# A change to a kernel

A Trainium2 kernel in Tile for eight cores. Each change is traced through the code before it is run; then its result is given, and at the end why.

## The inputs

From the reference program:

~~~python
kernel_name = 'mk_conv_seq_d1_conv_nchw256_4bc06a'
_drawn_inputs = setup_float32
def setup_float32(seed: int = 0):
    np.random.seed(seed)
    _w = jnp.asarray
    def _rec_inputs():
        import jax
        import jax.numpy as jnp
        _gk = jax.random.key(0)
        x = 7.22e-05 + 1 * jax.random.normal(jax.random.fold_in(_gk, 1), (32, 256, 32, 32), jnp.float32)
        return x
    x = _rec_inputs()
    def _L0_conv_setup():
        import jax, jax.numpy as jnp
        import numpy as np
        T_FRAME = 8
        BN_EPS = 1e-05
        def _conv1x1(x_flat, w, b):
            return jnp.einsum('oc,ncp->nop', w, x_flat) + b[None, :, None]
        key = jax.random.key(0)
        ks = jax.random.split(key, 9)
        N, C, H, W = (32, 256, 32, 32)
        scale = 1.0 / np.sqrt(C)
        return {'x': jax.random.normal(ks[0], (N, C, H, W), dtype=jnp.float32), 'w1': jax.random.normal(ks[1], (C, C), dtype=jnp.float32) * scale, 'b1': jax.random.normal(ks[2], (C,), dtype=jnp.float32) * 0.01, 'w2': jax.random.normal(ks[3], (C, C), dtype=jnp.float32) * scale, 'b2': jax.random.normal(ks[4], (C,), dtype=jnp.float32) * 0.01, 'w0': jax.random.normal(ks[5], (C, C), dtype=jnp.float32) * scale, 'b0': jax.random.normal(ks[6], (C,), dtype=jnp.float32) * 0.01, 'gamma': jax.random.normal(ks[7], (C,), dtype=jnp.float32) * 0.1 + 1.0, 'beta': jax.random.normal(ks[8], (C,), dtype=jnp.float32) * 0.01}
    _L0_conv_all = _L0_conv_setup()
    _L0_conv_in = {k: v for k, v in _L0_conv_all.items() if k in ('w1', 'b1', 'w2', 'b2', 'w0', 'b0', 'gamma', 'beta', )}
    del _L0_conv_all
    return {
        "x": x,
        "L0_conv_w1": _L0_conv_in["w1"],
        "L0_conv_b1": _L0_conv_in["b1"],
        "L0_conv_w2": _L0_conv_in["w2"],
        "L0_conv_b2": _L0_conv_in["b2"],
        "L0_conv_w0": _L0_conv_in["w0"],
        "L0_conv_b0": _L0_conv_in["b0"],
        "L0_conv_gamma": _L0_conv_in["gamma"],
        "L0_conv_beta": _L0_conv_in["beta"],
    }
def setup_float32(seed=0):
    import zlib
    import numpy as np
    out = dict(_drawn_inputs(seed))
    spreads = {}
    factors = {'L0_conv_b1': 8.0, 'L0_conv_b2': 8.0, 'L0_conv_b0': 8.0, 'L0_conv_beta': 8.0}
    for name, (base, spread) in spreads.items():
        noise = np.random.default_rng([zlib.crc32(name.encode()), seed]).standard_normal(out[name].shape)
        drawn = base * np.exp(spread * noise) if base else spread * noise
        out[name] = jnp.asarray(drawn.astype(out[name].dtype))
    for name, factor in factors.items():
        out[name] = (out[name] * factor).astype(out[name].dtype)
    return out
def setup_inputs():
    return {k: jnp.asarray(v).astype(jnp.bfloat16) for k, v in setup_float32(0).items()}
~~~

## The kernel

This version passes the check below.

~~~python
import contextlib
from concourse import bass, mybir
from concourse.libnrt import PhysicalAddress, logical_to_physical_core_id
from concourse.kernels.custom_comms.operand import get_peer_info
from concourse.masks import make_identity
BF = mybir.dt.bfloat16
F32 = mybir.dt.float32
F32R = mybir.dt.float32r
ET = mybir.EngineType
ACT = mybir.ActivationFunctionType
ALU = mybir.AluOpType
AX = mybir.AxisListType
P = 128
T = 8
NTOT = 32 * 1024
EPS = 1e-5
GROUP = [list(range(8))]
def input_shard_spec():
    return {"x": (("core_a", "core_b"), None, None, None)}
def route_to_rank0(arm):
    lg0 = arm.logical - arm.logical % 8
    p0 = PhysicalAddress.from_phys(
        logical_to_physical_core_id(lg0, arm.node_id_4, trn_type="TRN2"), node_id=arm.node_id_4)
    return get_peer_info(arm.pa, p0)
def kernel(tc, ins, outs):
    nc = tc.nc
    with contextlib.ExitStack() as es:
        es.enter_context(tc.manual_schedule(engines={ET.PE, ET.Activation, ET.DVE, ET.SP}))
        body(tc, nc, ins, outs, es)
def body(tc, nc, ins, outs, es):
    out = outs[0]
    x = ins["x"]
    xv = x.rearrange("f (c p) y z -> f p c (y z)", p=P)
    keep = es.enter_context(tc.sbuf_pool(name="keep", bufs=1))
    ps = es.enter_context(tc.psum_pool(name="ps", bufs=1))
    pr = tc.sbuf_pool(name="pr", bufs=1, side="right")
    prE = pr.__enter__()
    pss = tc.psum_pool(name="pss", bufs=1, side="right")
    psS = pss.__enter__()
    psx = [tc.psum_pool(name="ps0", bufs=1)]
    psx.append(psx[0].__enter__())
    def S_tile(name):
        return psS.tile([P, 2, 512], F32, name=name, tag="S", bufs=2)
    def S3_tile(name):
        return psx[1].tile([P, 2, 512], F32, name=name, tag="S3", bufs=1)
    def u_tile(name, dt=F32, n=512):
        return ps.tile([P, n], dt, name=name, tag="u", bufs=2)
    turn = [0]
    def c_tile(name, n=512):
        turn[0] += 1
        if (turn[0] - 1) % 4 < 2:
            return u_tile(name, n=n)
        return psx[1].tile([P, n], F32, name=name, tag="x", bufs=2)
    w1 = keep.tile([P, 2, 256], BF, name="w1")
    w2 = keep.tile([P, 2, 256], BF, name="w2")
    nc.sync.dma_start(out=w2[:], in_=ins["L0_conv_w2"].rearrange("(o p) c -> p o c", p=P))
    pid = nc.sync.partition_id()
    h = pid % 2
    w0 = keep.tile([P, 2, 256], BF, name="w0")
    xin = keep.tile([P, 2, T, 1024], BF, name="xin")
    vb = keep.tile([2, P], BF, name="vb")
    vecs = keep.tile([4, P], BF, name="vecs")
    def load_half(f, other, eng, h):
        start = 512 - h * 512 if other else h * 512
        eng.dma_start(out=xin[:, :, f, other * 512:(other + 1) * 512], in_=xv[f][:, :, bass.ds(start, 512)])
    def load_x(f):
        load_half(f, 0, nc.sync, h)
        load_half(f, 1, nc.sync, h)
    def row(nm):
        return ins[nm].rearrange("(o p) -> o p", p=P)
    nc.scalar.dma_start(out=w1[:], in_=ins["L0_conv_w1"].rearrange("(o p) c -> p o c", p=P))
    load_x(0)
    nc.sync.dma_start(out=w0[:], in_=ins["L0_conv_w0"].rearrange("(o p) c -> p o c", p=P))
    nc.scalar.dma_start(out=vb[:], in_=row("L0_conv_b1"))
    nc.gpsimd.dma_start(out=vecs[0:2, :], in_=row("L0_conv_gamma"))
    nc.gpsimd.dma_start(out=vecs[2:4, :], in_=row("L0_conv_beta"))
    w0T = keep.tile([P, 2, 256], BF, name="w0T")
    ident = keep.tile([P, P], BF, name="ident")
    make_identity(nc, ident[:])
    p1 = tc.sbuf_pool(name="p1", bufs=1)
    p1e = p1.__enter__()
    junk = p1e.tile([P, 512], BF, name="junk")
    nc.vector.memset(junk[:], 0.0)
    warm = S3_tile("warm")
    def warm_pe(n):
        for _ in range(n):
            nc.tensor.matmul(warm[:, 0, :], lhsT=junk[:, 0:P], rhs=junk[:], start=True, stop=True)
    warm_pe(5)
    z = keep.tile([P, 2, T, 512], BF, name="z")
    stat = keep.tile([P, 2, 2, T], F32, name="stat")
    nc.gpsimd.memset(stat[:], 0.0)
    pkt = [keep.tile([P, 3, 2], F32, name=f"pkt{hf}") for hf in range(2)]
    nmax = keep.tile([P, 28], F32, name="nmax")
    Lsum = keep.tile([P, 28], F32, name="Lsum")
    Rall = keep.tile([P, 28], F32, name="Rall")
    ones = keep.tile([P, 1], BF, name="ones")
    nc.gpsimd.memset(ones[:], 1.0)
    scr = keep.tile([P, 2], F32, name="scr")
    epst = keep.tile([P, 1], F32, name="epst")
    nc.gpsimd.memset(epst[:], EPS)
    load_x(1)
    load_x(2)
    ha = nc.scalar.partition_id() % 2
    for o in range(2):
        nc.sync.dma_start_transpose(out=w0T[:, :, o * P:(o + 1) * P], in_=w0[:, o, :])
    m_sb = keep.tile([P, 2, 256], BF, name="m_sb")
    r_sb = keep.tile([P, 2], F32, name="r_sb")
    vcol = keep.tile([P, 4], F32, name="vcol")
    b1c = keep.tile([P, 2], BF, name="b1c")
    attn = [(0, 0)] + [(t - 1, t - 2) for t in range(2, T)]
    a_of = [0, 0] + list(range(1, 7))
    qs, ETs, VT = {}, {}, {}
    late = []
    def q_mm1(i, half, kh, bank, t=slice(0, 512)):
        nc.tensor.matmul(bank, lhsT=m_sb[:, kh, half * P:(half + 1) * P], rhs=xin[:, kh, attn[i][0], t],
                         start=kh == 0, stop=kh == 1)
    def q_mm(i, half, bank):
        for kh in range(2):
            q_mm1(i, half, kh, bank)
    def do_q0():
        q_tiles(0)
        ta, tb = slice(0, P), slice(P, 512)
        qa = [u_tile(f"q0a{half}", n=P)[:] for half in range(2)]
        qb = [S3_tile("q0b0")[:, 0, 0:384], S_tile("q0b1")[:, 0, 0:384]]
        q_mm1(0, 0, 0, qa[0], ta)
        q_mm1(0, 0, 0, qb[0], tb)
        q_mm1(0, 1, 0, qa[1], ta)
        q_mm1(0, 0, 1, qa[0], ta)
        q_mm1(0, 1, 1, qa[1], ta)
        q_mm1(0, 1, 0, qb[1], tb)
        q_mm1(0, 0, 1, qb[0], tb)
        q_mm1(0, 1, 1, qb[1], tb)
        for t, q in ((ta, qa), (tb, qb)):
            nc.vector.tensor_scalar(qs[0][:, 0, t], q[0], r_sb[:, 0:1], None, ALU.add)
            nc.scalar.activation(qs[0][:, 1, t], q[1], ACT.Identity, bias=r_sb[:, 1:2])
    def q_tiles(i):
        qs[i] = p1e.tile([P, 2, 512], BF, name=f"q{i}", tag="q", bufs=3)
        ETs[i] = (prE if i else keep).tile([P, 8, 512], BF, name=f"ET{i}")
    def q_half(i, half):
        if half == 0:
            q_tiles(i)
        bank = c_tile(f"qp{i}_{half}")
        q_mm(i, half, bank[:])
        if half:
            nc.scalar.activation(qs[i][:, half, :], bank[:], ACT.Identity, bias=r_sb[:, half:half + 1])
        else:
            nc.vector.tensor_scalar(qs[i][:, half, :], bank[:], r_sb[:, half:half + 1], None, ALU.add)
    def do_q(i, banks, on_act=False):
        q_tiles(i)
        for half in range(2):
            q_mm(i, half, banks[half])
        if on_act:
            nc.scalar.activation(qs[i][:, 0, :], banks[0], ACT.Identity, bias=r_sb[:, 0:1])
        else:
            nc.vector.tensor_scalar(qs[i][:, 0, :], banks[0], r_sb[:, 0:1], None, ALU.add)
        nc.scalar.activation(qs[i][:, 1, :], banks[1], ACT.Identity, bias=r_sb[:, 1:2])
    def flush():
        while late:
            late.pop(0)()
    def do_S(i, tb, tile=S_tile, between=None):
        f2 = attn[i][1]
        sp = tile(f"sp{i}_{tb}")
        k = i * 4 + tb
        for kh in range(2):
            for n in range(2):
                nc.tensor.matmul(sp[:, n, :], lhsT=qs[i][:, kh, tb * P:(tb + 1) * P],
                                 rhs=xin[:, kh, f2, n * 512:(n + 1) * 512], start=kh == 0, stop=kh == 1)
        nc.vector.tensor_reduce(nmax[:, k:k + 1], sp[:], AX.XY, ALU.max, negate=True)
        if between:
            between()
        flush()
        E = prE.tile([P, 1024], BF, name=f"E{i}_{tb}", tag="E", bufs=6)
        nc.scalar.activation(E[:], sp[:].rearrange("p n t -> p (n t)"), ACT.Exp, bias=nmax[:, k:k + 1],
                             accum_out=Lsum[:, k:k + 1])
        def norm():
            nc.vector.reciprocal(Rall[:, k:k + 1], Lsum[:, k:k + 1])
            if k < 26:
                nc.gpsimd.tensor_scalar(E[:], E[:], Rall[:, k:k + 1], 1.0, ALU.mult, ALU.mult)
            else:
                nc.vector.tensor_scalar(E[:], E[:], Rall[:, k:k + 1], None, ALU.mult)
            nc.sync.dma_start_transpose(out=ETs[i][:, :, tb * P:(tb + 1) * P], in_=E[:])
        late.append(norm)
    def V_part(hf, f, kh, bank):
        if kh == 0:
            own = hf == 1 or f == T - 1
            VT[hf, f] = (keep if own else p1e).tile([P, 8, P], BF, name=f"VT{hf}_{f}",
                                                    tag=("VTl" if f == T - 1 else "VT1") if own else "VT0",
                                                    bufs=(1 if f == T - 1 else 3) if own else 7)
        for j in range(4):
            t = slice((kh * 4 + j) * P, (kh * 4 + j + 1) * P)
            for c in range(2):
                nc.tensor.matmul(bank[:, j * P:(j + 1) * P], lhsT=xin[:, c, f, t],
                                 rhs=w0T[:, c, hf * P:(hf + 1) * P], start=c == 0, stop=c == 1)
        def evac(act=kh == 1):
            dst = VT[hf, f][:, kh * 4:(kh + 1) * 4, :].rearrange("p j o -> p (j o)")
            if act:
                nc.scalar.copy(dst, bank)
            else:
                nc.vector.tensor_copy(dst, bank)
        return evac
    zps = {}
    def z_mm(hf, f, bank, js, t=slice(0, 512)):
        for j in js:
            nc.tensor.matmul(bank, lhsT=VT[hf, f][:, j, :], rhs=ETs[a_of[f]][:, j, t], start=j == 0, stop=j == 7)
    def z_stats(hf, f, bank, t=slice(0, 512), sums=None, later=False):
        s = [stat[:, hf, k, f:f + 1] for k in range(2)] if sums is None else sums
        n = t.stop - t.start
        sq = keep.tile([P, n], BF, name=f"sq{hf}_{f}_{n}", tag=f"sq{n}", bufs=1)
        nc.vector.tensor_scalar(z[:, hf, f, t], bank, 1.0, None, ALU.mult, ALU.add, accum_out=s[0])
        def square():
            return nc.scalar.activation(sq[:], bank, ACT.Square, scale=NTOT ** 0.5, accum_out=s[1])
        return square if later else square()
    rows = [slice(0, 384), slice(384, 512)]
    def z_last(hf):
        f = order[hf][-1]
        later = []
        for th in range(2):
            bank = c_tile(f"zl{hf}_{th}", n=rows[th].stop - rows[th].start)[:]
            z_mm(hf, f, bank, range(8), rows[th])
            k = [pkt[hf][:, 1 + th, i:i + 1] for i in range(2)]
            if th == 0:
                later.append(z_stats(hf, f, bank, rows[th], k, True))
                nc.vector.tensor_reduce(pkt[hf][:, 0, 0:1], stat[:, hf, 0], AX.X, ALU.add)
                nc.vector.tensor_reduce(pkt[hf][:, 0, 1:2], stat[:, hf, 1], AX.X, ALU.add)
            else:
                nc.scalar.activation(sqb[:], bank, ACT.Square, scale=NTOT ** 0.5, accum_out=k[1])
                nc.vector.tensor_scalar(z[:, hf, f, rows[th]], bank, 1.0, None, ALU.mult, ALU.add, accum_out=k[0])
        return later[0]()
    sqb = keep.tile([P, P], BF, name="sqb")
    order = [list(range(T)), [2, 3, 4, 5, 6, 7, 0, 1]]
    first = {}
    def prep_first(hf):
        first[hf] = zg, xb = [keep.tile([P, 3, 512], BF, name=f"{n}{hf}", tag=n, bufs=1) for n in ("zg", "xb")]
        f = order[hf][0]
        eng = nc.vector if hf else nc.gpsimd
        eng.tensor_scalar(zg[:], z[:, hf, f:f + 3, :], vcol[:, hf:hf + 1], 1.0, ALU.mult, ALU.mult)
        eng.tensor_scalar(xb[:], xin[:, hf, f:f + 3, 0:512], vcol[:, 2 + hf:3 + hf], 1.0, ALU.add, ALU.mult)
    vp = u_tile("vp", BF, 1024)
    nc.tensor.transpose(vp[:, 0:2], vb[:], ident[0:2, 0:2])
    nc.vector.tensor_copy(b1c[:], vp[:, 0:2])
    mp = [S_tile(f"mp{mh}") for mh in range(2)]
    for mh in range(2):
        for oh in range(2):
            nc.tensor.matmul(mp[mh][:, 0, 0:256], lhsT=w1[:, oh, mh * P:(mh + 1) * P], rhs=w2[:, oh, :],
                             start=oh == 0, stop=oh == 1)
    nc.vector.tensor_scalar(m_sb[:, 0, :], mp[0][:, 0, 0:256], 1.0 / 16, None, ALU.mult)
    nc.scalar.activation(m_sb[:, 1, :], mp[1][:, 0, 0:256], ACT.Identity, scale=1.0 / 16)
    rp = u_tile("rp")
    for mh in range(2):
        for oh in range(2):
            nc.tensor.matmul(rp[:, mh:mh + 1], lhsT=w2[:, oh, mh * P:(mh + 1) * P], rhs=b1c[:, oh:oh + 1],
                             start=oh == 0, stop=oh == 1)
    nc.vector.tensor_scalar(r_sb[:], rp[:, 0:2], 1.0 / 16, None, ALU.mult)
    do_q0()
    def prep_vecs():
        wp = c_tile("wp")[:].bitcast(BF)
        nc.tensor.transpose(wp[:, 0:4], vecs[:], ident[0:4, 0:4])
        nc.scalar.copy(vcol[:], wp[:, 0:4])
    do_S(0, 0, S_tile)
    def q1():
        flush()
        do_q(1, [u_tile("q1a")[:], u_tile("q1b")[:]])
    do_S(0, 1, S_tile, between=q1)
    load_half(3, 0, nc.sync, h)
    do_S(0, 2, S3_tile)
    load_half(3, 1, nc.sync, h)
    do_S(0, 3, S_tile)
    do_q(2, [u_tile("q2a")[:], u_tile("q2b")[:]])
    do_S(1, 0, S_tile)
    do_S(1, 1, S3_tile)
    psx[0].__exit__(None, None, None)
    psx[:] = [tc.psum_pool(name="ps1", bufs=1)]
    psx.append(psx[0].__enter__())
    def V0(f):
        def part(kh):
            bank = c_tile(f"v0_{f}_{kh}")[:]
            V_part(0, f, kh, bank)()
        return [lambda: part(0), lambda: part(1)]
    def q(i):
        return [lambda: q_half(i, 0), lambda: q_half(i, 1)]
    def z0(f):
        def first():
            zps[f] = c_tile(f"z0_{f}")[:]
            z_mm(0, f, zps[f], range(4))
        def second():
            z_mm(0, f, zps[f], range(4, 8))
            z_stats(0, f, zps[f])
        return [first], [second]
    zz = [z0(f) for f in range(T - 1)]
    work = [V0(0), [prep_vecs] + V0(1), zz[0][0], zz[0][1], q(3), zz[1][0], zz[1][1], q(4), V0(2), zz[2][0], zz[2][1],
            q(5), V0(3), zz[3][0], zz[3][1], q(6), V0(4), V0(5)[:1], zz[4][0], V0(5)[1:], zz[4][1], V0(6)[:1]]
    for u in range(6, 28):
        for w in work[u - 6]:
            w()
        do_S(u // 4, u % 4)
        if u % 4 in (2, 3) and u < 20:
            load_half(u // 4 + 3, u % 4 - 2, nc.scalar, ha)
    for w in V0(6)[1:] + V0(7):
        w()
    flush()
    nc.scalar.activation(scr[:, 0:1], ones[:], ACT.Sqrt)
    for f in (5, 6):
        for w in zz[f][0] + zz[f][1]:
            w()
    prep_first(0)
    pss.__exit__(None, None, None)
    psy = es.enter_context(tc.psum_pool(name="psy", bufs=1, side="right"))
    def y_tile(name, n=512):
        return psy.tile([P, n], F32, name=name, tag="y", bufs=4)
    p1.__exit__(None, None, None)
    tail = es.enter_context(tc.sbuf_pool(name="tail", bufs=1))
    recv = [tail.tile([P, 8 - 1, T, 512], BF, name="recv0")]
    gath = [keep.tile([P, 24, 2], F32, name=f"gath{hf}") for hf in range(2)]
    z_last(0)
    def V1(f):
        return [V_part(1, f, kh, y_tile(f"v1_{f}_{kh}")[:]) for kh in range(2)]
    def z1(f):
        bank = c_tile(f"z1_{f}")[:]
        z_mm(1, f, bank, range(8))
        return lambda later=False: z_stats(1, f, bank, later=later)
    sm = [keep.tile([P, 10], F32, name=f"sm{hf}") for hf in range(2)]
    def chain(hf):
        st, nvar, rstd, a, b, mg, nb = sm[hf][:, 0:2], *(sm[hf][:, 2 + i:3 + i] for i in range(6))
        g, be = vcol[:, hf:hf + 1], vcol[:, 2 + hf:3 + hf]
        zg, xb = first[hf]
        zo = [z[:, hf, f, :] for f in order[hf][0:3]]
        nc.vector.tensor_reduce(st, gath[hf][:].rearrange("p r k -> p k r"), AX.X, ALU.add)
        nc.vector.scalar_tensor_tensor(nvar, st[:, 0:1], st[:, 0:1], st[:, 1:2], ALU.mult, ALU.subtract)
        nc.vector.scalar_tensor_tensor(mg, st[:, 0:1], 1.0 / NTOT, g, ALU.mult, ALU.mult)
        nc.vector.tensor_scalar(nvar, nvar, 0.0, None, ALU.min)
        nc.scalar.activation(rstd, nvar, ACT.Sqrt, scale=-1.0 / (NTOT * NTOT), bias=epst[:])
        for k in range(2):
            nc.vector.tensor_scalar(zg[:, k, :], zg[:, k, :], mg, None, ALU.subtract)
        nc.vector.reciprocal(rstd, rstd)
        nc.scalar.activation(zg[:, 1, :], zg[:, 1, :], ACT.Identity, scale=rstd)
        nc.vector.scalar_tensor_tensor(nb, mg, -1.0, rstd, ALU.mult, ALU.mult)
        nc.vector.scalar_tensor_tensor(zo[0], zg[:, 0, :], rstd, xb[:, 0, :], ALU.mult, ALU.add)
        nc.scalar.activation(zg[:, 2, :], zg[:, 2, :], ACT.Identity, bias=nb, scale=rstd)
        nc.vector.tensor_tensor(a, g, rstd, ALU.mult)
        nc.vector.tensor_tensor(zo[1], zg[:, 1, :], xb[:, 1, :], ALU.add)
        nc.vector.tensor_tensor(b, nb, be, ALU.add)
        f = order[hf][3]
        nc.vector.tensor_tensor(zo[2], zg[:, 2, :], xb[:, 2, :], ALU.add)
        nc.vector.tensor_scalar(z[:, hf, f, :], z[:, hf, f, :], a, b, ALU.mult, ALU.add)
        add_x(hf, f)
        return a, b
    def add_x(hf, f):
        nc.vector.tensor_tensor(z[:, hf, f, :], z[:, hf, f, :], xin[:, hf, f, 0:512], ALU.add)
    def scale_z(hf, f, a, b):
        nc.scalar.activation(z[:, hf, f, :], z[:, hf, f, :], ACT.Identity, bias=b, scale=a)
    ov = out.rearrange("(v t) (h p) y x -> v h p t (y x)", v=4, h=2)
    n_sem = 16
    def broadcast(cc, sems, hf):
        inc = cc.remote_dma_broadcast_einops(gath[hf][:].rearrange("p (r a) k -> p r (a k)", a=3),
                                             pkt[hf][:].rearrange("p a k -> p (a k)"), remote_sem=sems[n_sem - 1],
                                             repeat="R p f -> S p R f")
        cc.wait_inc(sems[n_sem - 1], inc, acquire=[gath[hf][:]])
    pairs = [[slice(o[2 * k], o[2 * k] + 2) for k in range(4)] for o in order]
    def halves(p):
        return [slice(p.start, p.start + 1), slice(p.start + 1, p.stop)]
    def stores(cc, sems, hf, hold=None):
        parts = halves(pairs[hf][0]) + pairs[hf][1:]
        for arm in tc.SwitchCoreId([ET.Pool, ET.SP], n=256):
            r = arm.logical % 8
            if r == 0:
                cc.wait_entry_barrier(synchronizes=[])
                def send(dst, src):
                    return nc.sync.dma_start(out=dst, in_=src)
                def store(s, fs, hf=hf):
                    src = recv[hf][:, s - 1, fs] if s else z[:, hf, fs]
                    return send(ov[s // 2, hf][:, fs, (s % 2) * 512:(s % 2) * 512 + 512], src)
                def store2(s, fs):
                    if hf == 0 and fs is parts[-1]:
                        if s == 2:
                            store(2, fs)
                        return
                    if fs.stop - fs.start > 1:
                        store(s, fs)
                        store(s + 1, fs)
                    else:
                        send(ov[s // 2, hf][:, fs.start].rearrange("p (r a) -> p r a", r=2),
                             recv[hf][:, s - 1:s + 1, fs.start])
                own = halves(pairs[hf][0]) + halves(pairs[hf][1])
                if hf:
                    for s in range(3, 8):
                        one = store(s, pairs[0][-1], 0)
                        if s == 3:
                            tc.add_manual_dep(one.ins, hold.ins.name, mybir.DependencyInfo(
                                mybir.DependencyClass.Sync, mybir.DependencyReason.DATA), reason="behind the sums")
                        if s > 5:
                            store(0, own.pop(0))
                for fs in own:
                    store(0, fs)
                for k, fs in enumerate(parts):
                    cc.wait_inc(sems[k], 16 * 3, acquire=[recv[hf][:, 0:3, fs]])
                    store(1, fs)
                    store2(2, fs)
                    for s in (4, 6):
                        cc.wait_inc(sems[s // 2 * 5 - 5 + k], 8 * 2, acquire=[recv[hf][:, s - 1:s + 1, fs]])
                        store2(s, fs)
                    if k == 1:
                        store(0, parts[3])
                        store(0, parts[4])
            else:
                i = route_to_rank0(arm)
                for k, fs in enumerate(parts):
                    cc.remote_dma(recv[hf][:, r - 1, fs], z[:, hf, fs], remote_sem=sems[max(r // 2 - 1, 0) * 5 + k],
                                  pid=i.peer_pid, routing_id=i.peer_routing_id, dma_engine_mask=i.peer_dma_mask)
    o1 = order[1]
    with tc.collective(replica_groups=GROUP, shared_outs=[gath[0][:]] + [recv[0][:]], sems=2 * n_sem) as cc:
        broadcast(cc, cc.sems[n_sem:], 0)
        for ev in V1(o1[0]):
            ev()
        v1, s0, v2 = V1(o1[1]), z1(o1[0]), V1(o1[2])
        v1[0](True)
        a, b = chain(0)
        v1[1](True)
        s1, v3 = z1(o1[1]), V1(o1[3])
        for f in range(4, T):
            scale_z(0, f, a, b)
        v2[0](False)
        add_x(0, 4)
        v2[1](False)
        add_x(0, 5)
        s0 = s0(True)
        add_x(0, 6)
        v3[0](False)
        add_x(0, 7)
        s0()
        v3[1]()
        s1()
        stores(cc, cc.sems[n_sem:], 0)
    for k in range(2, T - 2):
        z1(o1[k])()
        for ev in V1(o1[k + 2]):
            ev()
    prep_first(1)
    pr.__exit__(None, None, None)
    tail1 = es.enter_context(tc.sbuf_pool(name="tail1", bufs=1, side="right"))
    recv.append(tail1.tile([P, 8 - 1, T, 512], BF, name="recv1"))
    with tc.collective(replica_groups=GROUP, shared_outs=[gath[1][:]] + [recv[1][:]], sems=n_sem, stream=1) as cc:
        z1(o1[T - 2])()
        hold = z_last(1)
        broadcast(cc, cc.sems, 1)
        a, b = chain(1)
        for f in o1[4:]:
            scale_z(1, f, a, b)
            add_x(1, f)
        stores(cc, cc.sems, 1, hold)
    psx[0].__exit__(None, None, None)
~~~

## The check

Each version is built for the chip and then run in the instruction-level simulator with its race detector on. The run must end, and the outputs must be finite and agree with the reference within bounds. A version can fail by a data race, a semaphore race, a deadlock, NaN or inf, wrong values, a read of memory that it has not written, or a refusal by the build. The simulator fills memory that was never written with NaN and refuses most reads of bytes that still belong to an earlier tile. Tile gives a tile its slot at its first write; tiles of one tag take their slots in the order in which the code first writes them, while other ready work may be reordered; a deadlock over slots is found when the kernel is built. The race detector takes semaphore waits and drains, with what follows from them, as order. Queue order serves between TensorE's matmuls and transposes, except in the row-tile case below; on another engine it does not order a compute instruction's write after an earlier compute instruction's read, whatever the distance. It also counts as data races, when nothing orders them, two engines on one PSUM bank and 32-partition quadrant, reads included; two matmuls from different row tiles of one tiling mode into one bank and quadrant; and two Pool instructions in which different Q7 cores both read or both write the same 16 partitions, the cores being counted from each operand's start partition. A wait on an engine's compute instruction covers its earlier compute instructions. Most reads of SBUF or PSUM bytes last written under another tensor's name are refused, padding included.

## Change 1, to the kernel above

~~~diff
--- before.py
+++ after.py
@@ -17,11 +17,11 @@
 GROUP = [list(range(8))]
 def input_shard_spec():
     return {"x": (("core_a", "core_b"), None, None, None)}
-def route_to_rank0(arm):
-    lg0 = arm.logical - arm.logical % 8
-    p0 = PhysicalAddress.from_phys(
-        logical_to_physical_core_id(lg0, arm.node_id_4, trn_type="TRN2"), node_id=arm.node_id_4)
-    return get_peer_info(arm.pa, p0)
+def route(arm, r):
+    there = arm.logical - arm.logical % 8 + r
+    p = PhysicalAddress.from_phys(
+        logical_to_physical_core_id(there, arm.node_id_4, trn_type="TRN2"), node_id=arm.node_id_4)
+    return get_peer_info(arm.pa, p)
 def kernel(tc, ins, outs):
     nc = tc.nc
     with contextlib.ExitStack() as es:
@@ -169,7 +169,7 @@
         if between:
             between()
         flush()
-        E = prE.tile([P, 1024], BF, name=f"E{i}_{tb}", tag="E", bufs=6)
+        E = prE.tile([P, 1024], BF, name=f"E{i}_{tb}", tag="E", bufs=12)
         nc.scalar.activation(E[:], sp[:].rearrange("p n t -> p (n t)"), ACT.Exp, bias=nmax[:, k:k + 1],
                              accum_out=Lsum[:, k:k + 1])
         def norm():
@@ -180,12 +180,12 @@
                 nc.vector.tensor_scalar(E[:], E[:], Rall[:, k:k + 1], None, ALU.mult)
             nc.sync.dma_start_transpose(out=ETs[i][:, :, tb * P:(tb + 1) * P], in_=E[:])
         late.append(norm)
+    for f in range(T):
+        VT[0, f] = (p1e if f < T - 1 else keep).tile([P, 8, P], BF, name=f"VT0_{f}", tag=f"VT0_{f}" if f < T - 1 else "VTl")
     def V_part(hf, f, kh, bank):
-        if kh == 0:
-            own = hf == 1 or f == T - 1
-            VT[hf, f] = (keep if own else p1e).tile([P, 8, P], BF, name=f"VT{hf}_{f}",
-                                                    tag=("VTl" if f == T - 1 else "VT1") if own else "VT0",
-                                                    bufs=(1 if f == T - 1 else 3) if own else 7)
+        if kh == 0 and hf:
+            VT[1, f] = keep.tile([P, 8, P], BF, name=f"VT1_{f}", tag="VTl" if f == T - 1 else "VT1",
+                                 bufs=1 if f == T - 1 else 3)
         for j in range(4):
             t = slice((kh * 4 + j) * P, (kh * 4 + j + 1) * P)
             for c in range(2):
@@ -256,6 +256,15 @@
         wp = c_tile("wp")[:].bitcast(BF)
         nc.tensor.transpose(wp[:, 0:4], vecs[:], ident[0:4, 0:4])
         nc.scalar.copy(vcol[:], wp[:, 0:4])
+    def exchange():
+        with tc.collective(replica_groups=GROUP, shared_outs=[VT[0, f][:, 4:8, :] for f in range(T)], sems=1) as cc:
+            for arm in tc.SwitchCoreId([ET.Pool], n=256):
+                i = route(arm, arm.logical % 8 ^ 1)
+                for f in range(T):
+                    cc.remote_dma(VT[0, f][:, 4:8, :], VT[0, f][:, 0:4, :], remote_sem=cc.sems[0], pid=i.peer_pid,
+                                  routing_id=i.peer_routing_id, dma_engine_mask=i.peer_dma_mask)
+                cc.wait_inc(cc.sems[0], bin(i.peer_dma_mask).count("1") * T,
+                            acquire=[VT[0, f][:, 4:8, :] for f in range(T)])
     do_S(0, 0, S_tile)
     def q1():
         flush()
@@ -272,36 +281,37 @@
     psx[:] = [tc.psum_pool(name="ps1", bufs=1)]
     psx.append(psx[0].__enter__())
     def V0(f):
-        def part(kh):
-            bank = c_tile(f"v0_{f}_{kh}")[:]
-            V_part(0, f, kh, bank)()
-        return [lambda: part(0), lambda: part(1)]
+        V_part(0, f, 0, c_tile(f"v0_{f}")[:])(f % 2 == 1)
     def q(i):
         return [lambda: q_half(i, 0), lambda: q_half(i, 1)]
     def z0(f):
-        def first():
-            zps[f] = c_tile(f"z0_{f}")[:]
-            z_mm(0, f, zps[f], range(4))
-        def second():
-            z_mm(0, f, zps[f], range(4, 8))
-            z_stats(0, f, zps[f])
-        return [first], [second]
-    zz = [z0(f) for f in range(T - 1)]
-    work = [V0(0), [prep_vecs] + V0(1), zz[0][0], zz[0][1], q(3), zz[1][0], zz[1][1], q(4), V0(2), zz[2][0], zz[2][1],
-            q(5), V0(3), zz[3][0], zz[3][1], q(6), V0(4), V0(5)[:1], zz[4][0], V0(5)[1:], zz[4][1], V0(6)[:1]]
+        def part(k):
+            if k == 0:
+                zps[f] = c_tile(f"z0_{f}")[:]
+            z_mm(0, f, zps[f], range(2 * k, 2 * k + 2))
+            if k == 3:
+                z_stats(0, f, zps[f])
+        return [lambda k=k: part(k) for k in range(4)]
+    work = {6: [lambda: V0(0), lambda: V0(1)], 7: [prep_vecs, lambda: V0(2), lambda: V0(3)],
+            8: [lambda: V0(4), lambda: V0(5)], 9: [lambda: V0(6), lambda: V0(7)], 10: q(3), 11: q(4), 12: q(5), 13: q(6)}
+    zq = [w for f in range(T - 1) for w in z0(f)]
+    for u in range(14, 28):
+        work[u] = [zq.pop(0) for _ in range(2 if u % 2 == 0 else 1)]
+    loads = {6: [(4, 0), (5, 0)], 7: [(6, 0), (7, 0)], 8: [(4, 1)], 10: [(5, 1)], 14: [(6, 1)], 16: [(7, 1)]}
     for u in range(6, 28):
-        for w in work[u - 6]:
+        for w in work[u]:
             w()
         do_S(u // 4, u % 4)
-        if u % 4 in (2, 3) and u < 20:
-            load_half(u // 4 + 3, u % 4 - 2, nc.scalar, ha)
-    for w in V0(6)[1:] + V0(7):
-        w()
+        for f, o in loads.get(u, ()):
+            load_half(f, o, nc.scalar, ha)
+        if u == 10:
+            exchange()
+    while len(zq) > 8:
+        zq.pop(0)()
     flush()
     nc.scalar.activation(scr[:, 0:1], ones[:], ACT.Sqrt)
-    for f in (5, 6):
-        for w in zz[f][0] + zz[f][1]:
-            w()
+    while zq:
+        zq.pop(0)()
     prep_first(0)
     pss.__exit__(None, None, None)
     psy = es.enter_context(tc.psum_pool(name="psy", bufs=1, side="right"))
@@ -311,9 +321,11 @@
     tail = es.enter_context(tc.sbuf_pool(name="tail", bufs=1))
     recv = [tail.tile([P, 8 - 1, T, 512], BF, name="recv0")]
     gath = [keep.tile([P, 24, 2], F32, name=f"gath{hf}") for hf in range(2)]
-    z_last(0)
     def V1(f):
         return [V_part(1, f, kh, y_tile(f"v1_{f}_{kh}")[:]) for kh in range(2)]
+    for ev in V1(order[1][0]):
+        ev()
+    z_last(0)
     def z1(f):
         bank = c_tile(f"z1_{f}")[:]
         z_mm(1, f, bank, range(8))
@@ -402,15 +414,13 @@
                         store(0, parts[3])
                         store(0, parts[4])
             else:
-                i = route_to_rank0(arm)
+                i = route(arm, 0)
                 for k, fs in enumerate(parts):
                     cc.remote_dma(recv[hf][:, r - 1, fs], z[:, hf, fs], remote_sem=sems[max(r // 2 - 1, 0) * 5 + k],
                                   pid=i.peer_pid, routing_id=i.peer_routing_id, dma_engine_mask=i.peer_dma_mask)
     o1 = order[1]
     with tc.collective(replica_groups=GROUP, shared_outs=[gath[0][:]] + [recv[0][:]], sems=2 * n_sem) as cc:
         broadcast(cc, cc.sems[n_sem:], 0)
-        for ev in V1(o1[0]):
-            ev()
         v1, s0, v2 = V1(o1[1]), z1(o1[0]), V1(o1[2])
         v1[0](True)
         a, b = chain(0)
~~~

### Trace

1. Hunks in order.
- `route_to_rank0` becomes `route(arm, r)`, with the target rank a parameter.
- E: tag "E" in `prE` goes from 6 slots to 12, +12288 bytes per partition.
- VT[0,f]: created up front, one tag per frame in `p1e` (f=7 in `keep`, "VTl"). `V_part` only makes VT[1,f].
- `exchange()`: new collective with one semaphore; 8 remote DMAs from VT[0,f][:, 0:4] into the peer's [:, 4:8], on Pool.
- `V0(f)`: only kh=0. z0 is cut into 4 parts. `work` is rebuilt by u, with q(3)..q(6) at u=10..13. `loads` are rescheduled on the Activation queue.
- V1 of frame 2 moves before `z_last(0)`; the call inside the collective is removed.
- `stores` calls `route(arm, 0)`.

2. Route. `there = arm.logical - arm.logical % 8 + r`; r=0 gives the old value. For the exchange r is `arm.logical % 8 ^ 1`; `%` binds tighter than `^`, so rank 5 goes to 4 and 4 to 5. Closed.

3. Meaning of the exchange. `load_half` puts a core's own half in columns 0:512 and the other half in 512:1024. In `ov[s // 2, hf]` with `(s % 2) * 512`, ranks 2v and 2v+1 hold the two halves of one frame group. The peer's j=0..3 tokens are therefore this core's j=4..7, in the same order. Values agree.

4. Semaphore count. Is `bin(i.peer_dma_mask).count("1") * T` the right sum? The kept waits take 16 per sender for ranks 1..3 and 8 per sender for ranks 4..7, which fits one increment per engine in the mask. Eight DMAs arrive and one wait covers the full total, so no partial count is used. How the mask is built is not printed.

5. Transposes beside remote writes. The Trainium skill's page on debugging hangs warns that crossbar transposes in flight with remote writes can hang the DMA rings. Tile orders a core's transposes against its own remote sends; ordering against writes that arrive is not shown. This stays a risk on hardware, and whether the simulator models it is not printed.

6. Loads. V0(4), V0(5) at u=8 read own halves issued after u=6; V0(6), V0(7) at u=9 read those issued after u=7. Other halves of frames 4 and 5 are loaded at u=8 and 10, before do_S reads them at u=20 and u=24. Frames 6 and 7 need no other half for S, but V1 reads theirs, loaded at u=14 and 16. Closed.

7. z0 parts. From u=14, even u pops 2 and odd u pops 1: u14 parts 0,1; u15 part 2; u20 parts 9,10; u24 parts 15,16; u27 part 20. That is 21 of 28. Frame f uses ET[f-1] for f≥1: frame 4 starts at u24 and needs ET3 (u12..15); frame 5 starts at u27 and needs ET4 (u16..19). The 7 left run after `flush()`. Frame 0's j=4,5 at u15 are ordered by `acquire=`. Only z0 uses `c_tile` in that span, and one accumulation is open at a time. Closed.

8. Space. `keep`, padded to 32 bytes: four weights 4096, xin 32768, vb/vecs/ident 768, z 16384, stat 128, pkt 64, nmax/Lsum/Rall 384, ones/scr/epst 96, m_sb 1024, r_sb/vcol/b1c 96, ET0 8192, VTl 2048, VT1 6144, sq512 1024, sq384 768, sqb 256, zg and xb 6144, gath 384, sm 128: 80896. `prE`: 6·8192 + 12·2048 = 73728. With recv0 57344 the sum is 211968, against about 212,800. It fits by about 850 bytes. Earlier, with `p1e` at 1024 + 6144 + 14336 = 21504, it is smaller. VT0 under seven tags takes what seven slots took.

9. Tag "q". `qs[i] = p1e.tile([P, 2, 512], BF, name=f"q{i}", tag="q", bufs=3)` is not in the diff. First writes run q0, q1, ..., q6, so q3 takes q0's slot, q4 q1's, q5 q2's, q6 q3's. Who still reads each at that time?
- q3 at u=10: q0 was last read by do_S(0, 3). Free.
- q4 at u=11: q1 was last read at u=7. Free.
- q5 at u=12: q2 was read at u=8..11, and `work[12]` runs before do_S(3, 0). Free.
- q6 at u=13: q3 is read by `do_S(u // 4, u % 4)` at u=12, 13, 14 and 15. Only u=12 is behind it.
Four q tiles are live at u=13: q3, q4 and q5 for u=12..23, and q6. There are three slots. Before the change q(6) stood at index 15, u=21, after q3's last read at u=15.

10. Can that wait resolve? q6's first write is `nc.vector.tensor_scalar(qs[i][:, half, :], ...)` at u=13. It needs q3's slot, so it needs the matmuls of do_S(3,1), (3,2) and (3,3) complete. DVE and PE are in `manual_schedule`, so the code's order stands on each. On DVE, the reduce of do_S(3,1), `nc.vector.tensor_reduce(nmax[:, k:k + 1], sp[:], ...)`, comes after the q6 write. The S tag has two slots: sp of u=13 and u=14 can take them once those of u=11 and u=12 are drained, but sp of u=15 reuses u=13's slot, whose reader is the blocked reduce. So the u=15 matmuls cannot run, q3 is not released, and the q6 write waits for ever. Moving other ready work cannot help, since every link is on a manually ordered engine or a slot.

11. Could the slot pass to q6 early, with q3's later reads seeing the wrong tile? A release depends on all accessors of the tile, and those at u=13..15 belong to q3. The slot is not given early, so the cycle stands.

12. Remaining places. Pool norms after u=10 queue behind the exchange wait; peers reach the exchange without those norms, and E has 12 slots, so no separate cycle shows there. V1(2) ahead of `z_last(0)` uses `y_tile`, already defined, and VT1 slots not yet used. New operands in `V_part` are as before.

13. Weighing. The exchange appears sound in value and count, the transpose and remote-write question is only possible, and space fits narrowly. The slot cycle on tag "q" is certain and is met while the build places tiles, before any simulation. Forecast: a deadlock over q6 waiting for q3's slot.

Verdict before the run: it deadlocks (chance of passing: 4 in 100).

### Result

The version deadlocked.

~~~text
concourse.bass_interp.DeadlockException: Deadlock detected!
Tile q6_2806 (needed by I-2811, InstTensorScalarPtr from kernel.py::147) is waiting for a slot of tag 'q' of pool 'p1' (bufs=3); all of that tag's slots are held by q3_434, q4_2764, q5_2785.
Tile sp3_3_2846 (needed by I-2847, InstMatmult from kernel.py::166) is waiting for a slot of tag 'S' of pool 'pss' (bufs=2); all of that tag's slots are held by sp3_1_2816, sp3_2_2832.
If the tiles on a line above must be live at the same time, raise bufs= for their tag or give some of them another tag.
Core 0, ins I-2821, InstTensorReduce from kernel.py::168 deadlocked waiting for instruction I-2811, InstTensorScalarPtr from kernel.py::147 to start in instruction I-2821
Core 0, ins I-2822, InstReciprocal from kernel.py::176 deadlocked waiting for instruction I-2821, InstTensorReduce from kernel.py::168 to start in instruction I-2822
Core 0, ins I-2823, InstTensorScalarPtr from kernel.py::178 deadlocked waiting for instruction I-2822, InstReciprocal from kernel.py::176 to complete in instruction I-2823
Core 0, ins I-2824, InstDmaTransposeAnt from kernel.py::181 deadlocked waiting for instruction I-2823, InstTensorScalarPtr from kernel.py::178 to complete in instruction I-2824
Core 0, ins I-2826, InstActivation from kernel.py::173 deadlocked waiting for instruction I-2821, InstTensorReduce from kernel.py::168 to complete in instruction I-2826
Core 0, ins I-2826, InstActivation from kernel.py::173 deadlocked waiting for instruction I-2815, InstActivation from kernel.py::145 to start in instruction I-2826
Core 0, ins I-2837, InstTensorReduce from kernel.py::168 deadlocked waiting for instruction I-2822, InstReciprocal from kernel.py::176 to start in instruction I-2837
Core 0, ins I-2838, InstReciprocal from kernel.py::176 deadlocked waiting for instruction I-2826, InstActivation from kernel.py::173 to complete in instruction I-2838
[cut]
~~~

## Trying a fix

Steps 9 and 10 found this: `q6_2806` is the tile asked for by I-2811, the three holders are q3, q4 and q5, and `sp3_3_2846` is step 10's blocked S tile. The repair supplies a fourth slot of tag "q", since four are live; `work` keeps its order.

~~~diff
--- before.py
+++ after.py
@@ -135,5 +135,5 @@
             nc.scalar.activation(qs[0][:, 1, t], q[1], ACT.Identity, bias=r_sb[:, 1:2])
     def q_tiles(i):
-        qs[i] = p1e.tile([P, 2, 512], BF, name=f"q{i}", tag="q", bufs=3)
+        qs[i] = p1e.tile([P, 2, 512], BF, name=f"q{i}", tag="q", bufs=4)
         ETs[i] = (prE if i else keep).tile([P, 8, 512], BF, name=f"ET{i}")
     def q_half(i, half):
~~~

With four slots q4, q5 and q6 take those of q0, q1 and q2, whose last reads are at u=3, 7 and 11, all before the new writes. `p1e` grows by 2048 bytes to 23552; with `keep` and `prE` that is 178176, and it is gone before `recv0` arrives. The total of 211968 there stays tight. The exchange has not yet run: its count from `peer_dma_mask` and its semaphore are the main open risks. Chance of passing: 66 in 100.

The patched version failed with a semaphore race.

~~~text
concourse.bass_interp.WorkerRaceCondition: Worker process crashed during simulation: 1 (exit code 1), 2 (exit code 1), 3 (exit code 1), 4 (exit code 1), 5 (exit code 1), 6 (exit code 1), 7 (exit code 1), 8 (exit code 1)
Worker 1 raised bass_rust.SemaphoreRace: core 6 (I-3134) increments semaphore 255:monotonic_255 from 18 to 20 and is ordered neither after Pool's earlier waits for it nor after every update those waits counted: on hardware it may be what one of them saw instead.
(The other workers' errors are in this exception's `raised`, and on stderr.)
~~~

### A second try, on top of the first

The slot fault is gone; a race that it hid now shows. The message's I-3134 on core 6 takes `monotonic_255` from 18 to 20. No printed line names that semaphore. The step of 2 from eight cores makes 16, so it is likely stream 0's entry barrier: `exchange()` fills it to 16, and the `shared_outs=[gath[0][:]] + [recv[0][:]]` collective, on the same default stream, signals again. Core 6 hears only from core 7 in the exchange. Nothing puts its second signal after another core's Pool wait for the first sixteen. The kernel above had one collective per stream. A repair must order any reuse after every core's first wait, or after every update those waits counted. Stream 1 supplies that: its other collective opens after `chain(0)` has taken all eight cores' packets. The message names no second semaphore.

~~~diff
--- before.py
+++ after.py
@@ -258,5 +258,6 @@
         nc.scalar.copy(vcol[:], wp[:, 0:4])
     def exchange():
-        with tc.collective(replica_groups=GROUP, shared_outs=[VT[0, f][:, 4:8, :] for f in range(T)], sems=1) as cc:
+        with tc.collective(replica_groups=GROUP, shared_outs=[VT[0, f][:, 4:8, :] for f in range(T)], sems=1,
+                           stream=1) as cc:
             for arm in tc.SwitchCoreId([ET.Pool], n=256):
                 i = route(arm, arm.logical % 8 ^ 1)
~~~

Stream 0 then serves one collective. On stream 1 the last one's signal needs `recv1`'s space, so frame 7's z1 matmuls, whose bank frame 3's sums drained after `chain(0)` read `gath[0]`; each core's packet follows its exchange wait. `cc.sems[0]` is perhaps shared with the last collective, but rank 0's ready signal orders that too. No bytes are added. Risks are the barrier reading of the message, the count from `peer_dma_mask` and the roughly 850 bytes to spare. Chance of passing: 66 in 100.

The patched version passed the check.

The patched version passed, though not on a chip. It differs from the failed try only in `stream=1`, so the run bears out that the unordered second use of stream 0 was the second fault. Stream 1 is now used twice as well, but in order. That `monotonic_255` is the entry barrier stays a guess. "Another core's Pool wait" is too wide: core 7's send to core 6 follows core 7's own wait. Both edits cure, and the E slots and early exchange stay.

## Why change 1 failed

The rule that decides the first fault, from the message and from slot allocation at the first write: where the engines are manually ordered and the blocked write stands ahead, on its engine, of work that the slot's remaining readers need, the tiles of a tag which the code's order makes live at the same time must fit its `bufs`. Before the change three slots were enough, since `q(6)` stood at u=21, after q3's last read at u=15.

The second fault has its own rule, which the race message states. A second collective on a stream adds to the count that the first one's wait looked at, if the semaphore is the stream's entry barrier, as the two runs suggest. The exchange passes data only within pairs of cores, so it does not tell a core that the other pairs have waited. The broadcast of `pkt[0]` goes from every core to every core, and the last collective opens behind its use. Before the change each stream had one collective, so there was no reuse to order.

On a chip. The build stops while the instructions are being ordered, so no program exists and nothing reaches a chip.

The trace in hindsight. The forecast was right. Steps 9 and 10 decided it, and recounting steps 7 and 8 gives 21 parts and 211968 bytes again.

Step 12 is false in "Pool norms after u=10 queue behind the exchange wait" if that means `cc.wait_inc`, which executes nothing by default and holds no engine.

Step 13 judged that "the exchange appears sound in value and count". Value and count are borne out by the patched version, but no step compared the exchange with the next collective on its stream, and there the second fault lay.

Step 4 left the mask unprinted. Its count and the space margin are supported by the patched version, which keeps both. Step 5's possible fault, transposes beside remote writes, also stands in the patched version, which was not run on a chip.

To carry over. When the producers of a rotating tag are moved earlier in a manually scheduled kernel, list each tile's first write and last read by loop trip and compare the number live together with `bufs`. Then see whether the blocked write stands ahead, on its engine, of work that the slot's remaining readers need. When a collective is added, also ask what orders the next one's signals on its stream after every core's earlier waits, or after the increments that those waits counted.
